# A change to a kernel

A Trainium2 kernel in raw Bass. Each change is traced through the code before it is run; then its result is given, and at the end why.

## The inputs

From the reference program:

~~~python
kernel_name = 'mk_cond_seq_d4_seqx_r8_f13a5c'
~~~

The reference program's inputs, by name, type and shape:

~~~text
x: float32 [2, 512, 144]
cond_1152: float32 [2, 144]
L0_cond_Wq: float32 [144, 144]
L0_cond_Wk: float32 [144, 144]
L0_cond_Wv: float32 [144, 144]
L0_cond_Wp: float32 [144, 144]
L0_cond_bp: float32 [144]
L0_cond_W1: float32 [144, 576]
L0_cond_b1: float32 [576]
L0_cond_W2: float32 [576, 144]
L0_cond_b2: float32 [144]
L0_cond_Wa: float32 [144, 864]
L0_cond_ba: float32 [864]
L1_cond_w_qkv: float32 [144, 432]
L1_cond_b_qkv: float32 [432]
L1_cond_w_proj: float32 [144, 144]
L1_cond_b_proj: float32 [144]
L1_cond_w_fc1: float32 [144, 576]
L1_cond_b_fc1: float32 [576]
L1_cond_w_fc2: float32 [576, 144]
L1_cond_b_fc2: float32 [144]
L1_cond_w_ada: float32 [144, 864]
L1_cond_b_ada: float32 [864]
L2_cond_W_qkv: float32 [144, 432]
L2_cond_b_qkv: float32 [432]
L2_cond_W_proj: float32 [144, 144]
L2_cond_b_proj: float32 [144]
L2_cond_W_fc1: float32 [144, 576]
L2_cond_b_fc1: float32 [576]
L2_cond_W_fc2: float32 [576, 144]
L2_cond_b_fc2: float32 [144]
L2_cond_W_ada: float32 [144, 864]
L2_cond_b_ada: float32 [864]
L3_cond_ln1_w: float32 [144]
L3_cond_ln1_b: float32 [144]
L3_cond_wq: float32 [144, 144]
L3_cond_wk: float32 [144, 144]
L3_cond_wv: float32 [144, 144]
L3_cond_wo: float32 [144, 144]
L3_cond_wo_b: float32 [144]
L3_cond_ln2_w: float32 [144]
L3_cond_ln2_b: float32 [144]
L3_cond_fc1_w: float32 [144, 576]
L3_cond_fc1_b: float32 [576]
L3_cond_fc2_w: float32 [576, 144]
L3_cond_fc2_b: float32 [144]
L3_cond_ada_w: float32 [144, 864]
L3_cond_ada_b: float32 [864]
~~~

## The kernel

This version passes the check below. Parts that the changes do not touch are left out, as marked.

~~~python
from contextlib import ExitStack
import concourse.bass as bass
from concourse import mybir
F32 = mybir.dt.float32
F32R = mybir.dt.float32r
BF16 = mybir.dt.bfloat16
ACT = mybir.ActivationFunctionType
ALU = mybir.AluOpType
AX_X = mybir.AxisListType.X
P = 128
LAYERS = 4
B, T, D = 2, 512, 144
HEADS = 16
HD = D // HEADS
HID = 4 * D
TT = T // P
QUAD = 4
GROUPS = HEADS // QUAD
DREM = D - P
REM = 3 * DREM + 2
SROWS = 3 * HD
MROW = SROWS
PADD = 32
SUM = 2 * HD
HT = -(-HID // P)
HLAST = HID - (HT - 1) * P
AT = {"copy": 1, "recip0": 2, "recip1": 2, "norm0": 3, "proj0": 4, "recip2": 3, "recip3": 4, "norm1": 5, "proj1": 6,
      "xhat": 8, "spread": 9, "w1": 10, "w20": 13, "w21": 14, "next_xhat": 16, "entry": 17, "stack": 29}
ENTRY = (1, 2, 3, 4, 8, 9, 10, 11, 6, 7)
GG0 = (0, 7, 8, 9, 11, 10, 13)
MOD, GATES, STACK1 = (6, 10, 14), (8, 12, 16, 20), 30
FIRST_LEAD = 10
SHIFT_AFTER = 1
PACE = (1, 0, 1, 0, 1, 0, 1, 1, 0, 1, 2, 2, 1, 2, 2, 1, 1, 1, 1, 1, 1, 1, 1, 1, 1, 1, 1, 1, 1, 1, 1, 1)
FIRST_PACE = (1, 1, 1, 2) + (1,) * 28
UNITS = [(l, b, g) for l in range(LAYERS) for b in range(B) for g in range(GROUPS)]
QUARTERS = TT * len(UNITS)
EPS = (1e-6, 1e-6, 1e-6, 1e-5)
MLP_FUNC = (ACT.Silu, ACT.Gelu_apprx_tanh, ACT.Gelu_apprx_tanh, ACT.Gelu)
NEG = -1e30
MODS = 4
NC = 8 + MODS * B
NR = 2 * GROUPS * P + D + HID
SCALE = HD ** -0.5
class Step:
    def __init__(self, kind, a, bj, n, l=0, b=0, half=0, side=0, gg=0, p=0, u=0, t=0, e=None, m=None):
        self.kind, self.a, self.bj, self.n = kind, a, bj, n
        self.l, self.b, self.half = l, b, half
        self.side, self.gg, self.p = side, gg, p
        self.u, self.t, self.e, self.m = u, t, e, m
def make_plan():
    plan = []
    jobs = {"a": 0, "b": 0}
    made = {}
    exps_last = set()
    def add(kind, a=0, bb=0, **k):
        plan.append(Step(kind, jobs["a"], jobs["b"], made.get(kind, 0), **k))
        jobs["a"] += a
        jobs["b"] += bb
        made[kind] = made.get(kind, 0) + 1
        if kind == "split":
            side = "split_k" if k["side"] else "split_q"
            made[side] = made.get(side, 0) + 1
    def chain(l, b):
        at = {}
        def put(key, kind, **k):
            at.setdefault(AT[key], []).append((kind, k))
        put("copy", "copy", b=b, gg=1)
        put("copy", "shuffle", gg=1)
        for p in range(TT):
            put(f"recip{p}", "recip", p=p)
            if p % 2:
                put(f"norm{p // 2}", "norm", l=l, b=b, gg=1, p=p // 2)
                put(f"proj{p // 2}", "proj", a=1, l=l, b=b, p=p // 2)
        put("xhat", "xhat", l=l, b=b, half=1)
        put("spread", "spread", bb=2, l=l, b=b, half=1)
        for m in range(HT):
            at.setdefault(AT["w1"] + m // 3, []).append(("w1", dict(bb=1, l=l, b=b, p=m)))
        exps_last.add(8 * GROUPS * (B * l + b + 1) + AT["w1"] + 1)
        for p in range(2):
            put(f"w2{p}", "w2", a=1, l=l, b=b, p=p)
        if l + 1 < LAYERS:
            put("next_xhat", "xhat", l=l + 1, b=b, half=0)
            for k, v in entry(l + 1, b).items():
                at.setdefault(AT["entry"] + k, []).extend(v)
        if b == B - 1 and l + 2 < LAYERS:
            put("stack", "stack", l=l + 2)
        return at
    def entry(l, b):
        at = {0: [("spread", dict(bb=2, l=l, b=b, half=0))]}
        for i, side in enumerate((0, 1) * GROUPS):
            at.setdefault(ENTRY[i], []).append(("qk", dict(bb=1, l=l, b=b, side=side, gg=i // 2)))
            at.setdefault(ENTRY[i] + 1, []).append(("split", dict(b=b, side=side, gg=i // 2)))
        for p in range(2):
            at.setdefault(ENTRY[8 + p], []).append(("v", dict(bb=1, l=l, b=b, p=p)))
        return at
    def place(first, pieces):
        for h, steps in pieces.items():
            dense.setdefault(first + h, []).extend(steps)
# ... lines 100 to 157 left out
        if e is not None and h in exps_last:
            add("exp", **exps)
    return plan
def span(l, tile):
    return P * tile if l == 0 else 0
def program(nc, A, out):
    plan = make_plan()
    ctx = ExitStack()
    with ctx:
        def sb(name, shape, dt=F32):
            return ctx.enter_context(nc.sbuf_tensor(name, shape, dt))
        def sem(name):
            return ctx.enter_context(nc.semaphore(name))
        X = sb("X", [P, B * TT, D])
# ... lines 172 to 179 left out
        sB = sb("sB", [P, B, D + 1])
        cT = sb("cT", [P, B])
        cR = sb("cR", [P, B])
        sT = sb("sT", [P, B])
        sR = sb("sR", [P, B])
        sTb = sb("sTb", [P, B, P])
        sRb = sb("sRb", [P, B, P])
        mod = sb("mod", [P, LAYERS, MODS, B])
        modr = sb("modr", [REM, LAYERS, MODS, B])
        lnw = sb("lnw", [P, 4])
        lnwr = sb("lnwr", [REM, 4])
        gate = sb("gate", [P, LAYERS, 2, B, D])
        consts = sb("consts", [P, NC])
        spare = sb("spare", [P, LAYERS])
        ident = sb("ident", [P, P])
        identb = sb("identb", [P, P], BF16)
        maskS = sb("maskS", [P, P], BF16)
        maskT = sb("maskT", [P, P], BF16)
        half = sb("half", [P, TT])
        Qs = sb("Qs", [P, B, GROUPS, T], F32R)
        Ks = sb("Ks", [P, B, GROUPS, T], F32R)
        Qz = sb("Qz", [P, 2, QUAD, T], F32R)
        Kz = sb("Kz", [P, 2, QUAD, T], F32R)
        V = sb("V", [P, B, TT, HEADS, PADD])
        probs = sb("probs", [P, 2 * QUAD, T])
        NM = MODS * (D + 1)
# ... lines 206 to 222 left out
        XE = 180
# ... lines 224 to 226 left out
        hrnd = sb("hrnd", [REM, T], F32R)
        hrem = sb("hrem", [REM, T], F32R)
        hid = sb("hid", [P, HT, T])
        adaT = hid[:, :, :].rearrange("p a b -> p (a b)")[:, 0:LAYERS * NM].rearrange("p (l n) -> p l n", l=LAYERS)
        adaT3 = [(probs[:, :, :] if l == 0 else w_2[:, l, :, :]).rearrange("p a b -> p (a b)")[0:3 * DREM, 0:NM]
                 for l in range(LAYERS)]
        gates_w = [w_1[:, 1, 0:2 * D]] + [
            w_qk[:, 1, :, :, :].rearrange("p a b c -> p (a b c)")[:, i * 2 * D:(i + 1) * 2 * D] for i in range(3)]
        ringA = ctx.enter_context(nc.psum_tensor("ringA", [P, 2, 2, T], F32))
        ringB = ctx.enter_context(nc.psum_tensor("ringB", [P, 3, T], F32))
        ctxP = ctx.enter_context(nc.psum_tensor("ctxP", [P, T], F32))
        small_in = sem("small_in")
        x_in = sem("x_in")
        w_in = [sem(f"w_in{l}") for l in range(LAYERS)]
        raw_in = sem("raw_in")
        c_in = sem("c_in")
        ada_in = [sem(f"ada_in{l}") for l in range(LAYERS)]
        gate_in = sem("gate_in")
        prod_ok = sem("prod_ok")
        ones_ok = sem("ones_ok")
        prod_used = sem("prod_used")
        cleared = sem("cleared")
        consts_ok = sem("consts_ok")
        pool_ops = sem("pool_ops")
        dve_ops = sem("dve_ops")
        silu_c = sem("silu_c")
        silu_b = sem("silu_b")
        mod_ok = sem("mod_ok")
        w_rounded = sem("w_rounded")
        w_ok = sem("w_ok")
        a_ready, a_free = sem("a_ready"), sem("a_free")
        b_ready, b_free = sem("b_ready"), sem("b_free")
        qk_ok = sem("qk_ok")
        xmain_ok = sem("xmain_ok")
        nmr_ok = sem("nmr_ok")
        apart_zero = sem("apart_zero")
        qz_in = [sem(f"qz_in{i}") for i in range(2)]
        kz_in = [sem(f"kz_in{i}") for i in range(2)]
# ... lines 265 to 296 left out
        n_c = [0]
        n_small = [0]
        block = ctx.enter_context(nc.Block())
        def load(eng, semaphore, dst, src, counter, i=0):
            eng.dma_start(dst, src).then_inc(semaphore, 16)
            counter[i] += 16
        def load_qkr(eng, l):
            if l >= 2:
                eng.wait_ge(b_ready, qk_done[l - 2, B - 1])
            if l > 0:
                eng.wait_ge(w_ok, l)
            load(eng, raw_in, raw_r[:, :], A["w_r"][l], n_raw)
            load(eng, w_in[l], w_qk[:, l % 2, :, :, :].rearrange("p s g c -> p (s g c)"), A["w_qk"][l], n_w, l)
        def load_w1(eng, l):
            if l >= 2:
                eng.wait_ge(b_ready, w1_done[l - 2, B - 1])
            load(eng, w_in[l], w_1[:, l % 2, :], A["w_1"][l], n_w, l)
        def load_rest(eng, l):
            load(eng, w_in[l], w_v[:, l, :], A["w_v"][l], n_w, l)
            load(eng, w_in[l], w_p[:, l, :, :], A["w_p"][l], n_w, l)
            load(eng, w_in[l], w_2[:, l, :, :], A["w_2"][l], n_w, l)
        def load_ada(eng, l):
            load(eng, ada_in[l], adaT[:, l, :], A["adaT_main"][l], n_ada, l)
            load(eng, ada_in[l], adaT3[l], A["adaT_rem"][l], n_ada, l)
        @block.sync
        def _(sp):
            x_v = A["x"].rearrange("b (t p) d -> p (b t) d", p=P)
            load_ada(sp, 0)
            sp.dma_start(X[:, :, :], x_v).then_inc(x_in, 16)
            load_qkr(sp, 0)
            for l in range(1, LAYERS):
                load_ada(sp, l)
            for l in range(LAYERS):
                load(sp, gate_in, gates_w[l], A["ada_main"][l], n_gate)
            load(sp, gate_in, adar, A["ada_rem"], n_gate)
            load_rest(sp, 0)
            load_w1(sp, 0)
            def apart(what, u):
                l, b, g = UNITS[u]
                src, dst, sems, side = (Qs, Qz, qz_in, 0) if what == "q" else (Ks, Kz, kz_in, 1)
                sp.wait_ge(qk_ok, qk_job[l, b, side, g].n + 1)
                if u < 2:
                    sp.wait_ge(apart_zero, 1)
                elif what == "q":
                    sp.wait_ge(a_ready, scores_before[4 * (u - 2) + 3])
                else:
                    sp.wait_ge(b_ready, exps_before[4 * (u - 2) + 3])
                for j in range(QUAD):
                    rows = slice(PADD * j, PADD * (j + 1))
                    sp.dma_start(dst[rows, u % 2, j, :].bitcast(F32),
                                 src[rows, b, g, :].bitcast(F32)).then_inc(sems[u % 2], 16)
            requested = projected = stacked = 0
            moved = {"q": 0, "k": 0}
            split, used = {"q": 0, "k": 0}, {"q": 0, "k": 0}
            for s in plan:
# ... lines 352 to 361 left out
                if s.kind == "gates" and s.l == LAYERS - 1:
                    sp.wait_ge(a_ready, gates_done)
                    load_qkr(sp, 1)
                    load_w1(sp, 1)
                    requested = 2
                    for l in range(1, LAYERS):
                        sp.wait_ge(mod_ok, l + 1)
                        load_rest(sp, l)
                projected += s.kind == "qk" and s.b == B - 1 and s.gg == GROUPS - 1 and s.side == 1
                stacked += s.kind == "stack"
                if 2 <= requested < min(projected + 2, stacked + 1, LAYERS):
                    load_qkr(sp, requested)
                    requested += 1
                if s.kind == "w1" and s.b == B - 1 and s.p == HT - 1 and s.l + 2 < LAYERS:
                    load_w1(sp, s.l + 2)
            out_v = out.rearrange("b (t p) d -> p (b t) d", p=P)
            half_batch = TT // 2
            for i in range(2 * B):
                tiles = slice(i * half_batch, (i + 1) * half_batch)
                sp.wait_ge(x_done, i + 1)
                sp.dma_start(out_v[:, tiles, :], X[:, tiles, :]).then_inc(stored, 16)
            sp.wait_ge(stored, 2 * B * 16)
        @block.scalar
        def _(act):
            load(act, c_in, cB[:, :, :], A["c"].rearrange("b (a d) -> a b d", a=1).broadcast_to([P, B, D]), n_c)
            load(act, c_in, cT[:, :], A["c_main"], n_c)
            load(act, c_in, cR[:, :], A["c_rem"], n_c)
            load(act, small_in, consts[:, :], A["consts"], n_small)
            load(act, small_in, lnw[:, :], A["ln_main"], n_small)
            load(act, small_in, lnwr[:, :], A["ln_rem"], n_small)
            load(act, small_in, modr[3 * DREM:REM, :, :, :].rearrange("p a b c -> p (a b c)"),
                 A["modones"], n_small)
            act.wait_ge(c_in, n_c[0])
            nc.scalar.activation(sB[:, :, 0:D], cB[:, :, :], ACT.Silu).then_inc(silu_c, 1)
            nc.scalar.activation(sT[:, :], cT[:, :], ACT.Silu).then_inc(silu_c, 1)
            nc.scalar.activation(sR[:, :], cR[:, :], ACT.Silu).then_inc(silu_c, 1)
            for s in plan:
                if s.kind == "exp" and s.e is not None:
                    l, b, g = UNITS[s.e // TT]
                    kt = s.e % TT
                    q0 = span(l, kt)
                    base = min(q0, T - 2 * P)
                    for i in range(2):
                        job = s.bj + i
                        j = 2 * s.p + i
                        act.wait_ge(b_ready, job + 1)
                        if s.e < 2 and j == 0:
                            act.wait_ge(mod_ok, 1)
                        if s.e >= 2:
                            act.wait_ge(pv_done, s.e - 1)
                        nc.scalar.activation(probs[:, QUAD * (s.e % 2) + j, q0:T],
                                             ringB[:, job % 3, q0 - base:T - base],
                                             ACT.Exp, scale=SCALE).then_inc(b_free, 1)
                elif s.kind == "spread":
                    v0 = 2 * s.half
                    act.wait_ge(mod_ok, s.l + 1)
                    act.wait_ge(b_ready, s.bj + 1)
                    if s.n >= 1:
                        act.wait_ge(hrem_ok, s.n)
                    for to in (yrem, hrnd):
                        last = nc.scalar.activation(to[:, :], ringB[0:REM, s.bj % 3, :], ACT.Identity,
                                                    scale=modr[:, s.l, v0 + 1, s.b:s.b + 1],
                                                    bias=modr[:, s.l, v0, s.b:s.b + 1])
                    last.then_inc(b_free, 1)
                    act.wait_ge(b_ready, s.bj + 2)
                    nc.scalar.activation(hmain[:, :], ringB[:, (s.bj + 1) % 3, :], ACT.Identity,
                                         scale=mod[:, s.l, v0 + 1, s.b:s.b + 1],
                                         bias=mod[:, s.l, v0, s.b:s.b + 1]).then_inc(b_free, 1)
                elif s.kind == "stack":
                    act.wait_ge(raw_in, 16 * (s.l + 1))
                    if s.l >= 2:
                        act.wait_ge(b_ready, w1_done[s.l - 2, B - 1])
                    nc.scalar.activation(w_r[:, s.l % 2, :], raw_r[:, :], ACT.Copy).then_inc(w_rounded, 1)
                elif s.kind == "qk":
                    act.wait_ge(b_ready, s.bj + 1)
                    if s.n >= 2:
                        act.wait_ge(qk_ok, s.n - 1)
                    nc.scalar.activation(part[:, s.n % 2, :], ringB[:, s.bj % 3, :], ACT.Copy)
                    nc.scalar.activation(full[:, s.n % 2, :], ringB[:, s.bj % 3, :], ACT.Copy).then_inc(b_free, 1)
                elif s.kind == "copy":
                    act.wait_ge(pv_done, 8 * (s.n + 1))
                    if s.n:
                        act.wait_ge(norm_ok, 2 * s.n)
                    if s.n == 0:
                        act.wait_ge(mod_ok, LAYERS)
                    nc.scalar.activation(ctxS[:, :], ctxP[:, :], ACT.Copy).then_inc(ctx_free, 1)
                elif s.kind == "xhat":
                    act.wait_ge(nmr_ok, s.n + 1)
                    if s.n >= 1:
                        act.wait_ge(b_ready, ln_steps[s.n - 1].bj + 2)
                    for tt in range(TT):
                        last = nc.scalar.activation(xe[:, tt, 0:P], X[:, s.b * TT + tt, 0:P], ACT.Identity,
                                                    scale=rstd[:, tt:tt + 1], bias=nmr[:, tt:tt + 1])
                    last.then_inc(xmain_ok, 1)
                elif s.kind == "v":
                    act.wait_ge(b_ready, s.bj + 1)
                    if s.n == 0:
                        act.wait_ge(cleared, 1)
                    for k in range(2):
                        tt = 2 * s.p + k
                        for gg in range(2):
                            src = ringB[:, s.bj % 3, k * D + gg * 8 * HD:k * D + (gg + 1) * 8 * HD].rearrange(
                                "p (s j d) -> p s j d", s=2, j=QUAD)
                            for sx in range(2):
                                h0 = 8 * gg + QUAD * sx
                                last = nc.scalar.activation(V[:, s.b, tt, h0:h0 + QUAD, HD * sx:HD * sx + HD],
                                                            src[:, sx], ACT.Copy)
                    last.then_inc(b_free, 1)
                elif s.kind == "w1":
                    rows = P if s.p < HT - 1 else HLAST
                    act.wait_ge(b_ready, s.bj + 1)
                    if s.n == 0:
                        act.wait_ge(ones_ok, 1)
                    nc.scalar.activation(hid[0:rows, s.p, :], ringB[0:rows, s.bj % 3, :],
                                         MLP_FUNC[s.l]).then_inc(b_free, 1)
        @block.gpsimd
        def _(pool):
            done = [0]
            def then(ins):
                done[0] += 1
                return ins.then_inc(pool_ops, 1)
            def settled():
                pool.wait_ge(pool_ops, done[0])
            then(nc.gpsimd.memset(half[:, :], -0.5))
            then(nc.gpsimd.memset(xe[:, :, D + 2 * DREM:XE], 0.0))
            for m in (ident, identb, maskS, maskT):
                then(nc.gpsimd.memset(m[:, :], 0.0))
            settled()
            for m in (ident, identb):
                then(nc.gpsimd.affine_select(out=m[:, :], in_=m[:, :], compare_op=ALU.not_equal, fill=1.0,
                                             base=0, pattern=[[-1, P]], channel_multiplier=1))
            then(nc.gpsimd.affine_select(out=maskS[:, :], in_=maskS[:, :], compare_op=ALU.is_ge, fill=NEG,
                                         base=0, pattern=[[-1, P]], channel_multiplier=1))
            then(nc.gpsimd.affine_select(out=maskT[:, :], in_=maskT[:, :], compare_op=ALU.is_ge, fill=NEG,
                                         base=0, pattern=[[1, P]], channel_multiplier=-1))
            settled()
            nc.gpsimd.memset(sB[:, :, D:D + 1], 1.0).then_inc(consts_ok, 1)
            pool.wait_ge(consts_ok, 1)
            def products(l):
                pool.wait_ge(ada_in[l], n_ada[l])
                for b in range(B):
                    if l:
                        pool.wait_ge(prod_used, B * (l - 1) + b + 1)
                    s_b = sB[:, b, :].rearrange("p (a k) -> p a k", a=1).broadcast_to([P, MODS, D + 1])
                    nc.gpsimd.tensor_tensor(prods[b].rearrange("p (v k) -> p v k", v=MODS),
                                            adaT[:, l, :].rearrange("p (v k) -> p v k", v=MODS), s_b,
                                            ALU.mult).then_inc(prod_ok, 1)
            def power(s):
                pool.wait_ge(stats_ok, s.n + 1)
                if s.n >= 1:
                    pool.wait_ge(xhat_ok, s.n)
                    pool.wait_ge(xmain_ok, s.n)
                nc.gpsimd.tensor_tensor(rstd[:, :], ve[:, :], half[:, :], ALU.pow).then_inc(rstd_ok, 1)
            pool.wait_ge(silu_c, 3)
            products(0)
            power(plan_xhat[0])
            then(nc.gpsimd.memset(V[:, :, :, :, HD:PADD], 0.0))
            then(nc.gpsimd.memset(V[:, :, :, :, 0:HD], 0.0))
            settled()
            for b in range(B):
                for sx in range(2):
                    v = V[:, b, :, :, SUM + sx:SUM + sx + 1].rearrange("p t (g s j) c -> p s (t g) (j c)", g=2, s=2)
                    then(nc.gpsimd.memset(v[:, sx], 1.0))
            settled()
            nc.gpsimd.memset(mrow[:, :, :], 0.0).then_inc(cleared, 1)
            then(nc.gpsimd.memset(Qz[:, :, :, :].bitcast(F32), 0.0))
            nc.gpsimd.memset(Kz[:, :, :, :].bitcast(F32), 0.0).then_inc(apart_zero, 1)
            for s in plan:
                if s.kind == "xhat" and s.n >= 1:
                    power(s)
                elif s.kind == "mod" and s.l >= 1:
                    products(s.l)
                    if s.l == LAYERS - 1:
                        pool.wait_ge(prod_ok, B * LAYERS)
                        nc.gpsimd.memset(hid[HLAST:HLAST + 1, HT - 1, :], 1.0).then_inc(ones_ok, 1)
                        pool.wait_ge(ones_ok, 1)
        @block.vector
        def _(dve):
            done = [0]
            def then(ins):
                done[0] += 1
                return ins.then_inc(dve_ops, 1)
            def settled():
                dve.wait_ge(dve_ops, done[0])
            dve.wait_ge(silu_c, 3)
            dve.wait_ge(consts_ok, 1)
            dve.wait_ge(small_in, n_small[0])
            then(nc.vector.tensor_scalar(sR[:, :], sR[:, :], consts[:, 4:5], consts[:, 5:6], ALU.mult, ALU.add))
            settled()
            then(nc.vector.tensor_copy(sTb[:, :, :], sT[:, :].rearrange("p (b a) -> p b a", a=1).broadcast_to([P, B, P])))
            nc.vector.tensor_copy(sRb[:, :, :], sR[:, :].rearrange("p (b a) -> p b a", a=1).broadcast_to(
                [P, B, P])).then_inc(silu_b, 1)
            def modulation(s):
                dve.wait_ge(ada_in[s.l], n_ada[s.l])
                for b in range(B):
                    for i, buf in enumerate((ctxS, sums)):
                        n = 2 * (D + 1)
                        s_b = sB[0:3 * DREM, b, :].rearrange("p (a k) -> p a k", a=1).broadcast_to(
                            [3 * DREM, 2, D + 1])
                        then(nc.vector.tensor_tensor(
                            buf[0:3 * DREM, 0:n].rearrange("p (v k) -> p v k", v=2),
                            adaT3[s.l][:, i * n:(i + 1) * n].rearrange("p (v k) -> p v k", v=2), s_b, ALU.mult))
                        shares[i] = done[0]
                    for i, buf in enumerate((ctxS, sums)):
                        dve.wait_ge(dve_ops, shares[i])
                        then(nc.vector.tensor_reduce(
                            modr[0:3 * DREM, s.l, 2 * i:2 * i + 2, b],
                            buf[0:3 * DREM, 0:n].rearrange("p (v k) -> p v k", v=2), AX_X, ALU.add))
                    dve.wait_ge(prod_ok, B * s.l + b + 1)
                    nc.vector.tensor_reduce(
                        mod[:, s.l, :, b], prods[b].rearrange("p (v k) -> p v k", v=MODS),
                        AX_X, ALU.add).then_inc(prod_used, 1)
                    settled()
                dve.wait_ge(prod_used, B * (s.l + 1))
                plus = consts[:, 8:8 + MODS * B]
                for rows, dst in ((P, mod), (3 * DREM, modr)):
                    cols = dst[0:rows, s.l, :, :].rearrange("p v b -> p (v b)")
                    then(nc.vector.tensor_tensor(cols, cols, plus[0:rows, :], ALU.add))
                settled()
                if s.l == LAYERS - 1:
                    for dst, wb in ((mod, lnw), (modr[0:3 * DREM], lnwr[0:3 * DREM])):
                        for h in range(2):
                            sh, sc = dst[:, s.l, 2 * h, :], dst[:, s.l, 2 * h + 1, :]
                            then(nc.vector.scalar_tensor_tensor(out=sh, in0=sc, scalar=wb[:, 2 * h:2 * h + 1],
                                                                in1=sh, op0=ALU.mult, op1=ALU.add))
                            settled()
                            then(nc.vector.tensor_scalar(sc, sc, wb[:, 2 * h + 1:2 * h + 2], None, ALU.mult))
                    settled()
                nc.vector.memset(spare[:, s.l:s.l + 1], 0.0).then_inc(mod_ok, 1)
            def statistics(b, tiles):
                for tt in tiles:
                    then(nc.vector.bn_stats(st[:, tt, :], X[:, b * TT + tt, :]))
            def aggregate(tiles):
                for tt in tiles:
                    then(nc.vector.bn_aggr(mv[:, tt, :], st[:, tt, :]))
            def variances(l):
                nc.vector.tensor_scalar(ve[:, :], mv[:, :, 1], EPS[l], None, ALU.add).then_inc(stats_ok, 1)
            def normalise(s):
                dve.wait_ge(rstd_ok, s.n + 1)
                if s.n >= 1:
                    dve.wait_ge(xmain_ok, s.n)
                nc.vector.scalar_tensor_tensor(out=nmr[:, :], in0=mv[:, :, 0], scalar=-1.0, in1=rstd[:, :],
                                               op0=ALU.mult, op1=ALU.mult).then_inc(nmr_ok, 1)
                if s.n >= 1:
                    dve.wait_ge(b_ready, ln_steps[s.n - 1].bj + 2)
# ... lines 607 to 614 left out
            def residual(s, h):
# ... lines 616 to 623 left out
                nc.vector.tensor_tensor(part_, ringA[:, s.a % 2, 0, 0:2 * D].rearrange("p (a d) -> p a d", d=D), g,
                                        ALU.mult).then_inc(a_free, 1)
                if s.p == 1 and not last_use:
                    dve.wait_ge(dve_ops, added[0])
# ... lines 628 to 630 left out
                dve.wait_ge(xmain_ok, normalised[s.l, s.b, h])
                add = nc.vector.tensor_tensor(xs, xs, part_, ALU.add)
                if last_use:
                    add.then_inc(x_done, 1)
                    return
                then(add)
                added[0] = done[0]
                if s.p == 1:
# ... lines 639 to 641 left out
                    statistics(s.b, tiles)
                    settled()
                    aggregate(tiles)
                    settled()
                    variances(s.l + h)
            shares = [0, 0]
            added = [0]
            shuffled = [0]
            inverted = [0]
            norms = 0
            for s in plan:
                if s.kind == "stats":
                    dve.wait_ge(x_in, 16)
                    if s.n > 0:
                        dve.wait_ge(xhat_ok, s.n)
                    statistics(s.b, range(TT))
                    settled()
                    aggregate(range(TT))
                    settled()
                    variances(0)
                elif s.kind == "mod":
                    modulation(s)
                elif s.kind == "gates":
                    dve.wait_ge(a_ready, s.a + 1)
                    to = gate[:, s.l, :, :, :].rearrange("p h b d -> p (h b d)")
                    then(nc.vector.tensor_copy(to[:, 0:3 * D], ringA[:, s.a % 2, 0, 0:3 * D]))
                    nc.vector.tensor_copy(to[:, 3 * D:4 * D], ringA[:, s.a % 2, 1, 0:D]).then_inc(a_free, 1)
                    settled()
                elif s.kind == "stack":
                    dve.wait_ge(w_rounded, s.l + 1)
                    nc.vector.scalar_tensor_tensor(out=w_r[:, s.l % 2, :], in0=w_r[:, s.l % 2, :].bitcast(F32),
                                                   scalar=consts[0:REM, 3:4], in1=raw_r[:, :],
                                                   op0=ALU.mult, op1=ALU.add).then_inc(w_ok, 1)
                elif s.kind == "max":
                    l, b, g = UNITS[s.m // TT]
                    qt = s.m % TT
                    n = P * (qt + 1) if l == 0 else T
                    if s.m == 0:
                        dve.wait_ge(cleared, 1)
                    dve.wait_ge(a_ready, s.a + 1)
                    if qt == 0 and s.p == 0 and s.m >= TT:
                        dve.wait_ge(mrow_ok, s.m // TT)
                    nc.vector.reduce_max(mx[:, qt, 2 * s.p:2 * s.p + 2], ringA[:, s.a % 2, :, 0:n],
                                         AX_X).then_inc(a_free, 1)
                    if qt == TT - 1 and s.p == 1:
                        dve.wait_ge(a_free, s.a + 1)
                        if s.m // TT >= 1:
                            dve.wait_ge(a_ready, shift_job[s.m // TT - 1] + 1)
                        cols = mrow[:, :, :].rearrange("p t (j c) -> p t j c", c=PADD)
                        then(nc.vector.tensor_scalar(cols[:, :, :, MROW], mx[:, :, :], -1.0, None, ALU.mult))
                        settled()
                        nc.vector.scalar_tensor_tensor(out=cols[:, :, :, MROW + 1], in0=mx[:, :, :], scalar=-1.0,
                                                       in1=cols[:, :, :, MROW], op0=ALU.mult,
                                                       op1=ALU.subtract).then_inc(mrow_ok, 1)
                elif s.kind == "shift":
                    l, b, g = UNITS[s.u]
                    dve.wait_ge(a_ready, s.a + 1)
                    nc.vector.tensor_tensor(Qs[:, b, g, :], ringA[:, s.a % 2, 0, :], Qs[:, b, g, :].bitcast(F32),
                                            ALU.add).then_inc(a_free, 1)
                elif s.kind == "xhat":
                    normalise(s)
                elif s.kind == "spread":
                    dve.wait_ge(b_free, s.bj + 1)
                    nc.vector.scalar_tensor_tensor(out=hrem[:, :], in0=hrnd[:, :].bitcast(F32),
                                                   scalar=consts[0:REM, 2:3], in1=yrem[:, :],
                                                   op0=ALU.mult, op1=ALU.add).then_inc(hrem_ok, 1)
                elif s.kind == "split":
                    dve.wait_ge(b_free, qk_steps[s.n].bj + 1)
                    dst = (Ks if s.side else Qs)[:, s.b, s.gg, :]
                    nc.vector.scalar_tensor_tensor(out=dst, in0=part[:, s.n % 2, :].bitcast(F32),
                                                   scalar=consts[:, s.side:s.side + 1],
                                                   in1=full[:, s.n % 2, :], op0=ALU.mult,
                                                   op1=ALU.add).then_inc(qk_ok, 1)
                elif s.kind == "shuffle":
                    dve.wait_ge(ctx_free, s.n + 1)
                    if norms:
                        dve.wait_ge(norm_ok, norms)
                    mask = [SUM + 1 if HD <= i < 2 * HD or i == SUM + 1 else SUM for i in range(PADD)]
                    nc.vector.stream_shuffle(sums[:, :], ctxS[:, :], mask).then_inc(sums_ok, 1)
                    shuffled[0] = s.n + 1
                elif s.kind == "recip":
# ... lines 723 to 726 left out
                elif s.kind == "norm":
                    cols = slice(s.p * 2 * P, (s.p + 1) * 2 * P)
                    dve.wait_ge(dve_ops, inverted[0])
                    nc.vector.tensor_tensor(ctxN[:, s.gg, cols], ctxS[:, cols], sums[:, cols],
                                            ALU.mult).then_inc(norm_ok, 1)
                    norms += 1
                elif s.kind == "proj":
# ... lines 734 to 737 left out
        def _(pe):
            def mm(out_, lhsT, rhs, start, stop):
                return nc.tensor.matmul(out_, lhsT, rhs, start=start, stop=stop)
            def claim_a(job):
                if job >= 2:
                    pe.wait_ge(a_free, job - 1)
            def claim_b(job):
                if job >= 3:
                    pe.wait_ge(b_free, job - 2)
            C_V = 2 * GROUPS * P
            C_1 = C_V + D
            def weights(s):
                pe.wait_ge(w_ok, s.l + 1)
                pe.wait_ge(w_in[s.l], n_w[s.l])
            pe.wait_ge(silu_b, 1)
            pe.wait_ge(silu_c, 3)
            for s in plan:
                if s.kind == "gates":
                    claim_a(s.a)
                    pe.wait_ge(gate_in, n_gate[0])
                    rows = slice(PADD * s.l, PADD * s.l + DREM + 1)
                    for h in range(2):
                        for b in range(B):
                            k, at = divmod(h * B + b, 3)
                            o = ringA[:, s.a % 2, k, at * D:(at + 1) * D]
                            mm(o, sTb[:, b, :], gates_w[s.l][:, h * D:(h + 1) * D], True, False)
                            last = mm(o, sRb[rows, b, :], adar[rows, h * D:(h + 1) * D], False, True)
                    last.then_inc(a_ready, 1)
                elif s.kind == "shift":
                    claim_a(s.a)
                    pe.wait_ge(mrow_ok, s.u + 1)
                    for qt in range(TT):
                        last = mm(ringA[:, s.a % 2, 0, qt * P:(qt + 1) * P], mrow[:, qt, :], identb[:, :], True, True)
                    last.then_inc(a_ready, 1)
                elif s.kind == "exp":
                    def score_t(i):
# ... lines 774 to 781 left out
                        if kt == 0 and j == 0:
                            pe.wait_ge(a_free, shift_job[unit] + 1)
                            pe.wait_ge(kz_in[unit % 2], 16 * QUAD * (unit // 2 + 1))
                        last = mm(ringB[:, job % 3, 0:T - base], Kz[:, unit % 2, j, kt * P:(kt + 1) * P],
                                  Qs[:, b, g, base:T], True, l > 0)
# ... lines 787 to 790 left out
                    def weigh():
# ... lines 792 to 794 left out
                        q0 = span(l, kt)
                        pe.wait_ge(b_free, exps_before[e])
                        if kt == 0 and g == 0:
                            pe.wait_ge(b_free, v_done[l, b])
                        if kt == 0 and g % 2 == 0 and e >= 8:
                            pe.wait_ge(ctx_free, e // 8)
                        for j in range(QUAD):
                            last = mm(ctxP[PADD * j:PADD * (j + 1), q0:T], V[:, b, kt, QUAD * g + j, :],
# ... lines 803 to 811 left out
                elif s.kind == "max":
# ... lines 813 to 817 left out
                    if qt == 0 and s.p == 0:
                        pe.wait_ge(qk_ok, qk_job[l, b, 1, g].n + 1)
                        pe.wait_ge(qz_in[unit % 2], 16 * QUAD * (unit // 2 + 1))
                    for i in range(2):
                        j = 2 * s.p + i
# ... lines 823 to 828 left out
                elif s.kind == "proj":
                    claim_a(s.a)
                    weights(s)
                    pe.wait_ge(norm_ok, norm_done[s.l, s.b, s.p])
                    for k in range(2):
                        tt = 2 * s.p + k
# ... lines 835 to 838 left out
                elif s.kind == "spread":
                    if s.n == 0:
                        pe.wait_ge(consts_ok, 1)
                    pe.wait_ge(xhat_ok, s.n + 1)
                    for i, (c0, rows) in enumerate(((P, REM), (0, P))):
                        claim_b(s.bj + i)
                        if i:
                            pe.wait_ge(xmain_ok, s.n + 1)
                        for tt in range(TT):
                            last = nc.tensor.transpose(ringB[0:rows, (s.bj + i) % 3, tt * P:(tt + 1) * P],
                                                       xe[:, tt, c0:c0 + rows], ident[:, :])
                        last.then_inc(b_ready, 1)
                elif s.kind == "qk":
                    claim_b(s.bj)
                    weights(s)
                    ln = ln_job[s.l, s.b, 0]
                    pe.wait_ge(b_free, ln.bj + 2)
                    pe.wait_ge(hrem_ok, ln.n + 1)
                    mm(ringB[:, s.bj % 3, :], w_qk[:, s.l % 2, s.side, s.gg, :], hmain[:, :], True, False)
                    at = (GROUPS * s.side + s.gg) * P
# ... lines 859 to 867 left out
                elif s.kind == "w1":
                    ln = ln_job[s.l, s.b, 1]
                    weights(s)
                    pe.wait_ge(b_free, ln.bj + 2)
                    pe.wait_ge(hrem_ok, ln.n + 1)
                    m = s.p
                    rows = P if m < HT - 1 else HLAST
# ... lines 875 to 879 left out
                elif s.kind == "w2":
                    claim_a(s.a)
                    pe.wait_ge(ones_ok, 1)
                    pe.wait_ge(b_free, w1_done[s.l, s.b])
                    for i in range(2):
                        tt = 2 * s.p + i
# ... lines 886 to 891 left out
def kernel(**inputs):
# ... lines 893 to 895 left out
    I = {name: np.asarray(a) for name, a in inputs.items()}
# ... lines 897 to 900 left out
    w1 = [I["L0_cond_W1"], I["L1_cond_w_fc1"], I["L2_cond_W_fc1"], I["L3_cond_fc1_w"]]
# ... lines 902 to 908 left out
    def stack(w):
        s = np.zeros((w.shape[0], HEADS, PADD), w.dtype)
        s[:, :, 0:SROWS] = np.tile(w.reshape(-1, HEADS, HD), (1, 1, 3))
        return s.reshape(-1, HEADS * PADD)
# ... lines 913 to 929 left out
    c_rem = np.zeros((P, B), np.float32)
# ... lines 931 to 944 left out
    consts = np.zeros((P, NC), np.float32)
# ... lines 946 to 959 left out
    for name, a in {"x": I["x"], "c_main": I["cond_1152"].T[0:P], "c_rem": c_rem, "ln_main": ln[0:P],
# ... lines 961 to 966 left out
        args[name] = nc.dram_tensor(f"in_{name}", a.shape, mybir.dt.from_np(a.dtype), kind="ExternalInput").ap()
    out = nc.dram_tensor("out_x", (B, T, D), F32, kind="ExternalOutput").ap()
# ... lines 969 to 971 left out
~~~

## The check

Each version is built for the chip and then run in the instruction-level simulator with its race detector on. The run must end, and the outputs must be finite and agree with the reference within bounds. A version can fail by a data race, a semaphore race, a deadlock, NaN or inf, wrong values, a read of memory that it has not written, or a refusal by the build. The simulator fills memory that was never written with NaN and refuses most reads of bytes that still belong to an earlier tile.

## Change 1, to the kernel above

~~~diff
--- before.py
+++ after.py
@@ -24,8 +24,10 @@
 SUM = 2 * HD
 HT = -(-HID // P)
 HLAST = HID - (HT - 1) * P
-AT = {"copy": 1, "recip0": 2, "recip1": 2, "norm0": 3, "proj0": 4, "recip2": 3, "recip3": 4, "norm1": 5, "proj1": 6,
+AT_MOST = {"copy": 1, "recip0": 2, "recip1": 2, "norm0": 3, "proj0": 4, "recip2": 3, "recip3": 4, "norm1": 5, "proj1": 6,
       "xhat": 8, "spread": 9, "w1": 10, "w20": 13, "w21": 14, "next_xhat": 16, "entry": 17, "stack": 29}
+AT_LAST = {"copy": 1, "recip0": 2, "recip1": 2, "norm0": 2, "recip2": 3, "recip3": 3, "norm1": 3, "proj0": 4, "proj1": 4,
+           "xhat": 5, "spread": 6, "w1": 7, "w20": 9, "w21": 9}
 ENTRY = (1, 2, 3, 4, 8, 9, 10, 11, 6, 7)
 GG0 = (0, 7, 8, 9, 11, 10, 13)
 MOD, GATES, STACK1 = (6, 10, 14), (8, 12, 16, 20), 30
@@ -63,6 +65,7 @@
             made[side] = made.get(side, 0) + 1
     def chain(l, b):
         at = {}
+        AT = AT_LAST if (l, b) == (LAYERS - 1, B - 1) else AT_MOST
         def put(key, kind, **k):
             at.setdefault(AT[key], []).append((kind, k))
         put("copy", "copy", b=b, gg=1)
@@ -190,7 +193,7 @@
         lnwr = sb("lnwr", [REM, 4])
         gate = sb("gate", [P, LAYERS, 2, B, D])
         consts = sb("consts", [P, NC])
-        spare = sb("spare", [P, LAYERS])
+        spare = sb("spare", [P, LAYERS + 1])
         ident = sb("ident", [P, P])
         identb = sb("identb", [P, P], BF16)
         maskS = sb("maskS", [P, P], BF16)
@@ -236,7 +239,7 @@
         ringB = ctx.enter_context(nc.psum_tensor("ringB", [P, 3, T], F32))
         ctxP = ctx.enter_context(nc.psum_tensor("ctxP", [P, T], F32))
         small_in = sem("small_in")
-        x_in = sem("x_in")
+        x_in = [sem(f"x_in{b}") for b in range(B)]
         w_in = [sem(f"w_in{l}") for l in range(LAYERS)]
         raw_in = sem("raw_in")
         c_in = sem("c_in")
@@ -249,6 +252,7 @@
         consts_ok = sem("consts_ok")
         pool_ops = sem("pool_ops")
         dve_ops = sem("dve_ops")
+        half_ok = sem("half_ok")
         silu_c = sem("silu_c")
         silu_b = sem("silu_b")
         mod_ok = sem("mod_ok")
@@ -321,9 +325,10 @@
         @block.sync
         def _(sp):
             x_v = A["x"].rearrange("b (t p) d -> p (b t) d", p=P)
+            sp.dma_start(X[:, 0:TT, :], x_v[:, 0:TT, :]).then_inc(x_in[0], 16)
             load_ada(sp, 0)
-            sp.dma_start(X[:, :, :], x_v).then_inc(x_in, 16)
             load_qkr(sp, 0)
+            sp.dma_start(X[:, TT:B * TT, :], x_v[:, TT:B * TT, :]).then_inc(x_in[1], 16)
             for l in range(1, LAYERS):
                 load_ada(sp, l)
             for l in range(LAYERS):
@@ -384,15 +389,18 @@
         @block.scalar
         def _(act):
             load(act, c_in, cB[:, :, :], A["c"].rearrange("b (a d) -> a b d", a=1).broadcast_to([P, B, D]), n_c)
-            load(act, c_in, cT[:, :], A["c_main"], n_c)
-            load(act, c_in, cR[:, :], A["c_rem"], n_c)
+            load(act, small_in, cT[:, :], A["c_main"], n_small)
+            load(act, small_in, cR[:, :], A["c_rem"], n_small)
             load(act, small_in, consts[:, :], A["consts"], n_small)
             load(act, small_in, lnw[:, :], A["ln_main"], n_small)
             load(act, small_in, lnwr[:, :], A["ln_rem"], n_small)
             load(act, small_in, modr[3 * DREM:REM, :, :, :].rearrange("p a b c -> p (a b c)"),
                  A["modones"], n_small)
+            act.wait_ge(half_ok, 1)
+            nc.scalar.activation(spare[:, LAYERS:LAYERS + 1], half[:, 0:1], ACT.Silu)
             act.wait_ge(c_in, n_c[0])
             nc.scalar.activation(sB[:, :, 0:D], cB[:, :, :], ACT.Silu).then_inc(silu_c, 1)
+            act.wait_ge(small_in, n_small[0])
             nc.scalar.activation(sT[:, :], cT[:, :], ACT.Silu).then_inc(silu_c, 1)
             nc.scalar.activation(sR[:, :], cR[:, :], ACT.Silu).then_inc(silu_c, 1)
             for s in plan:
@@ -482,7 +490,7 @@
                 return ins.then_inc(pool_ops, 1)
             def settled():
                 pool.wait_ge(pool_ops, done[0])
-            then(nc.gpsimd.memset(half[:, :], -0.5))
+            nc.gpsimd.memset(half[:, :], -0.5).then_inc(half_ok, 1)
             then(nc.gpsimd.memset(xe[:, :, D + 2 * DREM:XE], 0.0))
             for m in (ident, identb, maskS, maskT):
                 then(nc.gpsimd.memset(m[:, :], 0.0))
@@ -512,7 +520,7 @@
                     pool.wait_ge(xhat_ok, s.n)
                     pool.wait_ge(xmain_ok, s.n)
                 nc.gpsimd.tensor_tensor(rstd[:, :], ve[:, :], half[:, :], ALU.pow).then_inc(rstd_ok, 1)
-            pool.wait_ge(silu_c, 3)
+            pool.wait_ge(silu_c, 1)
             products(0)
             power(plan_xhat[0])
             then(nc.gpsimd.memset(V[:, :, :, :, HD:PADD], 0.0))
@@ -543,16 +551,23 @@
                 return ins.then_inc(dve_ops, 1)
             def settled():
                 dve.wait_ge(dve_ops, done[0])
-            dve.wait_ge(silu_c, 3)
-            dve.wait_ge(consts_ok, 1)
-            dve.wait_ge(small_in, n_small[0])
-            then(nc.vector.tensor_scalar(sR[:, :], sR[:, :], consts[:, 4:5], consts[:, 5:6], ALU.mult, ALU.add))
-            settled()
-            then(nc.vector.tensor_copy(sTb[:, :, :], sT[:, :].rearrange("p (b a) -> p b a", a=1).broadcast_to([P, B, P])))
-            nc.vector.tensor_copy(sRb[:, :, :], sR[:, :].rearrange("p (b a) -> p b a", a=1).broadcast_to(
-                [P, B, P])).then_inc(silu_b, 1)
+            def spread_silu():
+                dve.wait_ge(silu_c, 3)
+                then(nc.vector.tensor_scalar(sR[:, :], sR[:, :], consts[:, 4:5], consts[:, 5:6],
+                                             ALU.mult, ALU.add))
+                settled()
+                for dst, src in ((sTb, sT), (sRb, sR)):
+                    cols = src[:, :].rearrange("p (b a) -> p b a", a=1).broadcast_to([P, B, P])
+                    if dst is sTb:
+                        then(nc.vector.tensor_copy(dst[:, :, :], cols))
+                    else:
+                        nc.vector.tensor_copy(dst[:, :, :], cols).then_inc(silu_b, 1)
             def modulation(s):
                 dve.wait_ge(ada_in[s.l], n_ada[s.l])
+                if s.l == 0:
+                    dve.wait_ge(silu_c, 1)
+                    dve.wait_ge(consts_ok, 1)
+                    dve.wait_ge(small_in, n_small[0])
                 for b in range(B):
                     for i, buf in enumerate((ctxS, sums)):
                         n = 2 * (D + 1)
@@ -651,7 +666,7 @@
             norms = 0
             for s in plan:
                 if s.kind == "stats":
-                    dve.wait_ge(x_in, 16)
+                    dve.wait_ge(x_in[s.b], 16)
                     if s.n > 0:
                         dve.wait_ge(xhat_ok, s.n)
                     statistics(s.b, range(TT))
@@ -668,6 +683,8 @@
                     nc.vector.tensor_copy(to[:, 3 * D:4 * D], ringA[:, s.a % 2, 1, 0:D]).then_inc(a_free, 1)
                     settled()
                 elif s.kind == "stack":
+                    if s.l == 0:
+                        spread_silu()
                     dve.wait_ge(w_rounded, s.l + 1)
                     nc.vector.scalar_tensor_tensor(out=w_r[:, s.l % 2, :], in0=w_r[:, s.l % 2, :].bitcast(F32),
                                                    scalar=consts[0:REM, 3:4], in1=raw_r[:, :],
@@ -749,12 +766,11 @@
             def weights(s):
                 pe.wait_ge(w_ok, s.l + 1)
                 pe.wait_ge(w_in[s.l], n_w[s.l])
-            pe.wait_ge(silu_b, 1)
-            pe.wait_ge(silu_c, 3)
             for s in plan:
                 if s.kind == "gates":
                     claim_a(s.a)
                     pe.wait_ge(gate_in, n_gate[0])
+                    pe.wait_ge(silu_b, 1)
                     rows = slice(PADD * s.l, PADD * s.l + DREM + 1)
                     for h in range(2):
                         for b in range(B):
~~~

### Trace

1. Hunks in order.
 - `AT` becomes `AT_MOST`; new `AT_LAST` (slots for the last chain).
 - `chain` binds a local `AT` by (l, b).
 - `spare` grows from [P, 4] to [P, 5].
 - `x_in` becomes two semaphores; `half_ok` is new.
 - SP: X arrives in two DMAs, tiles 0:4 and 4:8.
 - ACT: cT and cR count on `small_in`; a warm-up Silu goes half → spare column 4; a `small_in` wait precedes the Silu of sT.
 - Pool: the half memset signals `half_ok` instead of `pool_ops`; the wait before `products(0)` drops from 3 to 1.
 - DVE: the head moves into `spread_silu`, called at stack 0; modulation 0 gets three waits; stats waits on `x_in[s.b]`.
 - PE: the waits on `silu_b` and `silu_c` at the top go; gates waits on `silu_b`.

2. Slots of the last chain, (3, 1). HID = 576, so HT = 5. Slot 1: copy, shuffle. Slot 2: recip0, recip1, norm0. Slot 3: recip2, recip3, norm1. Slot 4: proj0, proj1. Slot 5: xhat. Slot 6: spread. Slot 7: w1 for m = 0..2; slot 8: m = 3, 4. Slot 9: w2 for p = 0, 1. Does insertion order put norm0 after recip1? The loop runs `put(f"recip{p}", ...)` before the `if p % 2` norm, so yes. Are keys missing from `AT_LAST`? next_xhat and entry sit under `if l + 1 < LAYERS`, stack under `l + 2 < LAYERS`; at l = 3 none is looked up.

3. Can the compressed order break the rings? `add` stamps a and bj from counters in plan order, and all engines walk the same plan. proj0 and proj1 get consecutive a jobs in two slots, each with `claim_a`; job a waits for `a_free` a-1. Five w1 jobs run in ringB's three slots; w2 waits for `w1_done`. hid is rewritten by ACT only after `b_ready` of a w1 matmul that PE issued after the w2 matmuls of (3, 0); the Trainium skill, page on TensorE, states that MATMULs start and complete in program order. The (3, 0) chain ends at its slot 14, before the last chain's head, 32 slots later by the exps_last formula. No ring conflict appears.

4. Does swapping norm1 before proj0 harm sums or ctxS? The norm on DVE still waits on `inverted[0]` after its recips, and PE's proj waits on `norm_done[s.l, s.b, s.p]`. The buffer behind `part_` is in left-out lines of residual; with norm1 earlier, the last read of sums and ctxS by a norm now precedes both residuals, which adds no hazard. The xhat step still follows the p = 1 statistics on DVE and `power` still waits for `stats_ok`. Whether left-out lines of make_plan name `AT` cannot be told.

5. `exps_last` for the last chain receives 8·4·8 + 7 + 1 = 264 instead of 267. The quarters number 4·32 = 128, two slots each, so exps end near 256; only `e is not None` adds an exp there. No exp is lost on the printed lines.

6. X in halves. SP writes tiles 0:TT with `x_in[0]` and TT:B*TT with `x_in[1]`, 16 each. DVE stats reads `X[:, b * TT + tt, :]` after `x_in[s.b]` ≥ 16, so b = 0 reads 0..3 and b = 1 reads 4..7. ACT's xhat reads X after `nmr_ok`, downstream of those stats through `stats_ok` and `rstd_ok`. Residuals on DVE come after the same waits. Separate semaphores mean neither DMA can fill the other's count.

7. Load counts. `c_in` now counts only cB: 16. `small_in` counts cT, cR, consts, lnw, lnwr, modr: 6·16 = 96. ACT's wait is built after all six loads, and the vector block is traced after the scalar block, so both read 96, the full total. cT and cR are read by Silu after that wait; cB after `c_in` 16.

8. Is half ordered before `power` on Pool? The memset no longer feeds `pool_ops`, so its own increment is not among those that `settled()` counts; Pool program order alone is not a fence between cores, as the Trainium skill's GPSIMD engine page warns. The chain is: memset → `half_ok` → ACT `act.wait_ge(half_ok, 1)` → ACT sB Silu → `silu_c` → Pool `pool.wait_ge(silu_c, 1)` → `power`. That wait closes it transitively. The remaining `then` counts stay consistent, since `done` drops with the increment.

9. Warm-up Silu: in half[:, 0:1], written; out spare column 4, index LAYERS, inside [P, 5]. DVE writes columns 0..3 only, and nobody reads column 4. SBUF operands are legal for ACT. Growth is 4 bytes per partition; the total cannot be formed.

10. `silu_c` at 1. All three increments come from ACT, which the Trainium skill's PSUM page calls strict FIFO, so value 1 means the sB Silu. `products(0)` reads sB: columns 0:D from that Silu, column D from Pool's own memset, after its `consts_ok` wait. DVE's modulation 0 waits for silu_c 1, `consts_ok` and small_in before reading sB and consts. Neither reads sT or sR.

11. Does DVE read consts before any wait covers it, if stack 0 stands before mod 0? `spread_silu` waits for silu_c 3, and ACT produced the second and third only after `small_in` 96. So consts[:, 4:6] and consts[0:REM, 3:4] are ordered in either plan order. The in-place update of sR is followed by `settled()` before the sRb copy. sTb is written before sRb on the same queue; `silu_b` rides on the later copy, the same pair of writes as before the move.

12. Removed PE waits. sTb and sRb are read in gates, which now waits on `silu_b`. PE's ident and identb still come under `consts_ok`, waited on in spread n = 0, since Pool settled them before that memset. The xe memset is settled there too, and DVE's normalise follows `rstd_ok` from Pool.

13. Can gates wait for ever? `silu_b` comes from DVE's stack 0. A stack with l = 0 must exist and come ahead of layer 0's qk, because `weights` waits for `w_ok` ≥ s.l + 1 and only stack raises `w_ok`. GATES slots start at 8, among later scores; the exact placement is in left-out make_plan lines. ACT's startup needs only Pool's first memset and DMAs; Pool needs ACT's first Silu, DMAs and, before `power`, DVE's first stats. No cycle appears.

14. Weighing. The riskiest new access is `power` reading half, whose memset no longer feeds `pool_ops`; `pool.wait_ge(silu_c, 1)`, behind ACT's `half_ok` wait, orders it. The residual risk lies in left-out lines: other uses of `AT` and where stack 0 falls. The forecast is a pass.

Verdict before the run: it passes the check (chance of passing: 87 in 100).

### Result

The version passed the check.

## Why change 1 passed

A near version failed with a semaphore race:

~~~text
SemaphoreRace: SP (I-57) increments semaphore 101:x_in from 16 to 32 and is not ordered after DVE (I-2907)'s wait for it >= 16, which can be met by SP (I-52) (incremented it to 16) and also by this update: on hardware the wait may pass after either.
~~~

From that version to this one:

~~~diff
--- before.py
+++ after.py
@@ -240,5 +240,5 @@
         ctxP = ctx.enter_context(nc.psum_tensor("ctxP", [P, T], F32))
         small_in = sem("small_in")
-        x_in = sem("x_in")
+        x_in = [sem(f"x_in{b}") for b in range(B)]
         w_in = [sem(f"w_in{l}") for l in range(LAYERS)]
         raw_in = sem("raw_in")
@@ -326,8 +326,8 @@
         def _(sp):
             x_v = A["x"].rearrange("b (t p) d -> p (b t) d", p=P)
-            sp.dma_start(X[:, 0:TT, :], x_v[:, 0:TT, :]).then_inc(x_in, 16)
+            sp.dma_start(X[:, 0:TT, :], x_v[:, 0:TT, :]).then_inc(x_in[0], 16)
             load_ada(sp, 0)
             load_qkr(sp, 0)
-            sp.dma_start(X[:, TT:B * TT, :], x_v[:, TT:B * TT, :]).then_inc(x_in, 16)
+            sp.dma_start(X[:, TT:B * TT, :], x_v[:, TT:B * TT, :]).then_inc(x_in[1], 16)
             for l in range(1, LAYERS):
                 load_ada(sp, l)
@@ -667,5 +667,5 @@
             for s in plan:
                 if s.kind == "stats":
-                    dve.wait_ge(x_in, 16 * (s.n + 1))
+                    dve.wait_ge(x_in[s.b], 16)
                     if s.n > 0:
                         dve.wait_ge(xhat_ok, s.n)
@@ -677,6 +677,4 @@
                 elif s.kind == "mod":
                     modulation(s)
-                    if s.l == 1:
-                        spread_silu()
                 elif s.kind == "gates":
                     dve.wait_ge(a_ready, s.a + 1)
@@ -686,4 +684,6 @@
                     settled()
                 elif s.kind == "stack":
+                    if s.l == 0:
+                        spread_silu()
                     dve.wait_ge(w_rounded, s.l + 1)
                     nc.vector.scalar_tensor_tensor(out=w_r[:, s.l % 2, :], in0=w_r[:, s.l % 2, :].bitcast(F32),
~~~

The change splits one X load into two DMAs, and the first statistics start before the second half needs to have arrived. That is where it could most easily break. The near version counted both DMAs on one `x_in` and waited `16 * (s.n + 1)`. The message names DVE's wait for `>= 16`, which the DMA that took the count to 16 can meet, but so can the one that takes it to 32. The DMA engine page gives the mechanism: up to 16 engines finish independently, each adding 1, and completion is not FIFO per issuing engine. Two DMAs in flight on one semaphore can therefore fill a count before the first has landed, and `bn_stats` could then read X tiles 0 to 3 stale.

The passing version gives each half its own semaphore: `X[:, 0:TT, :]` on `x_in[0]`, `X[:, TT:B * TT, :]` on `x_in[1]`. DVE waits `dve.wait_ge(x_in[s.b], 16)` before reading tiles `b * TT + tt`, so only the matching DMA can meet each wait. The rule comes from the message and the skill page. In the kernel before the change, a single DMA fed `x_in`, so its wait for 16 had one source. The move of `spread_silu` also differs, but the message does not concern it.

On a chip. No chip run of this version is shown, and a pass in the simulator leaves that open.

The trace in hindsight. Step 6 decided it: "neither DMA can fill the other's count" is the property whose absence the near version's message reports. Its tile ranges and the 16 per semaphore recount correctly, as do 96 for `small_in` in step 7 and 264 against 267 in step 5. Step 8 orders half before `power` through `half_ok` and `silu_c`. Steps 4, 5 and 13 rested partly on left-out lines of residual and make_plan; the pass settles, for the simulator, that no stall arises from where stack 0 falls and that the compressed slots give right values. The final weighing named `power` as riskiest, whereas the near version broke at X.

To carry over. When one load is split into several DMAs so that a consumer can start on the first part, check that each part has its own semaphore, or that the later part's increment is ordered after the earlier part's increment or after the wait for it, and that each wait names the part it reads; without such an order, a rising count on a shared one can be met by the other DMA.
